# A change to a kernel

A Trainium2 kernel in Tile for eight cores. Each change is traced through the code before it is run; then its result is given, and at the end why.

## The inputs

From the reference program:

~~~python
kernel_name = 'mk_hybrid_d1_jaxref_r8_ee8180'
~~~

The reference program's inputs, by name, type and shape, before any split over the cores:

~~~text
L0_attn_a_x: bfloat16 [16, 256, 128]
L0_attn_a_Wq: bfloat16 [128, 128]
L0_attn_a_bq: bfloat16 [128]
L0_attn_a_Wk: bfloat16 [128, 128]
L0_attn_a_bk: bfloat16 [128]
L0_attn_a_Wv: bfloat16 [128, 128]
L0_attn_a_bv: bfloat16 [128]
L0_attn_a_Wp: bfloat16 [128, 128]
L0_attn_a_bp: bfloat16 [128]
L0_attn_b_Wq: bfloat16 [128, 128]
L0_attn_b_bq: bfloat16 [128]
L0_attn_b_Wk: bfloat16 [128, 128]
L0_attn_b_bk: bfloat16 [128]
L0_attn_b_Wv: bfloat16 [128, 128]
L0_attn_b_bv: bfloat16 [128]
L0_attn_b_Wo: bfloat16 [128, 128]
L0_attn_b_bo: bfloat16 [128]
L0_attn_b_rel_emb: bfloat16 [257, 8]
L0_ffn_gate_weight: bfloat16 [8, 128]
L0_ffn_w1: bfloat16 [8, 512, 128]
L0_ffn_b1: bfloat16 [8, 512]
L0_ffn_w2: bfloat16 [8, 128, 512]
L0_ffn_b2: bfloat16 [8, 128]
~~~

## The kernel

This version passes the check below. Lines that stand in the diff are not repeated here, as marked.

~~~python
# ... lines 1 to 44 stand in the diff
        ps = es.enter_context(tc.psum_pool(name="ps", bufs=2))
# ... lines 46 to 206 stand in the diff
                PE.transpose(t[0:8, k * 128:k * 128 + 128], rel[:, k], ident)
            V.tensor_copy(R[:, 128:385], t[0:8, 0:257])
# ... lines 209 to 338 stand in the diff
~~~

## The check

Each version is built for the chip and then run in the instruction-level simulator with its race detector on. The run must end, and the outputs must be finite and agree with the reference within bounds. A version can fail by a data race, a semaphore race, a deadlock, NaN or inf, wrong values, a read of memory that it has not written, or a refusal by the build. The simulator fills memory that was never written with NaN and refuses most reads of bytes that still belong to an earlier tile. Tile gives a tile its slot at its first write; tiles of one tag take their slots in the order in which the code first writes them, while other ready work may be reordered; a deadlock over slots is found when the kernel is built.

## Change 1, to the kernel above

~~~diff
--- before.py
+++ after.py
@@ -1,44 +1,46 @@
+import contextlib
+from statistics import NormalDist
 import numpy as np
 import ml_dtypes
 import concourse.bass as bass
 import concourse.tile as tile
 from concourse import mybir
 F32 = mybir.dt.float32
+I32 = mybir.dt.int32
 BF = mybir.dt.bfloat16
 ALU = mybir.AluOpType
 ACTF = mybir.ActivationFunctionType
 AX = mybir.AxisListType
+PEE = mybir.EngineType.PE
 GROUP = [list(range(8))]
 KTH = 4 * 128 * 6
 NALL = 16 * 256 * 8
-ROUNDS = 10
+ROUNDS = 4
 SCALE = 8.0 ** -0.5
+ZK = NormalDist().inv_cdf(KTH / NALL)
+DENS = NALL * NormalDist().pdf(ZK)
 def input_shard_spec():
     return {"L0_attn_a_x": (("core_a", "core_b", "hbm"), None, None)}
-def _consts():
-    c = {}
-    p = np.arange(128)
-    c["ident"] = np.eye(128)
-    c["maskh"] = (p[:, None] // 8 == np.arange(16)[None, :])
-    c["maskp"] = ((p[:, None] % 32) // 8 == np.arange(4)[None, :])
-    c["dsel"] = (p[:, None] % 8 == p[None, :] % 8)
-    c["maskt"] = (p[:, None] // 8 == np.arange(512)[None, :] % 16)
-    s = np.zeros((128, 248))
-    s[np.arange(8), 120 + np.arange(8)] = 1.0
-    c["selb"] = s
-    c["ones"] = np.ones((128, 128))
+def _table(c):
     offs, o = {}, 0
     for k, v in c.items():
         offs[k] = (o, o + v.shape[1])
         o += v.shape[1]
     return np.concatenate([np.asarray(v, np.float32) for v in c.values()], axis=1).astype(ml_dtypes.bfloat16), offs
+def _consts():
+    p = np.arange(128)
+    a = {"ident": np.eye(128), "maskp": (p[:, None] % 32) // 8 == np.arange(4)[None, :],
+         "maskq": (p[:, None] % 64) // 8 == np.arange(8)[None, :], "ones": np.ones((128, 128))}
+    s = np.zeros((128, 184))
+    s[np.arange(8), 56 + np.arange(8)] = 1.0
+    s[np.arange(8), 120 + np.arange(8)] = 1.0
+    return _table(a), _table({"selb": s})
 def kernel(tc, ins, outs):
     nc = tc.nc
     V, S, G, PE, SY = nc.vector, nc.scalar, nc.gpsimd, nc.tensor, nc.sync
     out = outs[0]
-    carr, coff = _consts()
+    (car, coff), (car2, coff2) = _consts()
     I = {k[3:]: v for k, v in ins.items()}
-    import contextlib
     with contextlib.ExitStack() as es:
         sb = es.enter_context(tc.sbuf_pool(name="sb", bufs=1))
         wk = es.enter_context(tc.sbuf_pool(name="wk", bufs=2))
@@ -46,161 +48,229 @@
         def T(shape, dt, name):
             return sb.tile(shape, dt, name=name)
         def big():
-            return ps.tile([128, 1024], F32, tag="big", name="big", bufs=3)
+            return ps.tile([128, 1024], F32, tag="big", name="big", bufs=2)
+        def acc():
+            return ps.tile([128, 512], F32, tag="acc", name="acc", bufs=2)
         def sm(dt=F32):
             return ps.tile([128, 512 if dt == F32 else 1024], dt, tag="sm", name="sm", bufs=2)
-        xb = T([128, 4, 128], BF, "xb")
-        SY.dma_start(out=xb[:], in_=I["attn_a_x"][:, :, :].rearrange("b (i p) c -> p (b i) c", p=128))
-        wa = T([128, 4, 128], BF, "wa")
-        for n, k in enumerate(["Wq", "Wk", "Wv", "Wp"]):
-            SY.dma_start(out=wa[:, n], in_=I["attn_a_" + k][:, :])
-        cst = T([128, carr.shape[1]], BF, "cst")
-        S.dma_start(out=cst[:], in_=nc.inline_tensor(carr, name="ctab")[:, :])
+        def row(v):
+            return v[:].rearrange("(o c) -> o c", o=1)
+        xb = T([128, 2, 2, 128], BF, "xb")
+        SY.dma_start(out=xb[:].rearrange("p b i c -> p b (i c)"), in_=I["attn_a_x"][:, :, :].rearrange("b (p i) c -> p b (i c)", i=2))
+        cst = T([128, car.shape[1]], BF, "cst")
+        G.dma_start(out=cst[:], in_=nc.inline_tensor(car, name="ctab")[:, :])
         C = {k: cst[:, a:b] for k, (a, b) in coff.items()}
         ident = C["ident"]
-        rows = T([64, 128], BF, "rows")
-        V.memset(rows[:], 0.0)
-        S.dma_start(out=rows[0:32, :], in_=I["ffn_b1"][:, :].rearrange("e (j p) -> (e j) p", p=128))
-        rn = ["attn_a_bq", "attn_a_bk", "attn_a_bv", "attn_b_bq", "attn_b_bk", "attn_b_bv"]
-        for n, k in enumerate(rn):
-            S.dma_start(out=rows[32 + n:33 + n, :], in_=I[k][:].rearrange("(o c) -> o c", o=1))
+        wa = T([128, 4, 128], BF, "wa")
+        rowa = T([3, 128], BF, "rowa")
+        for n, k in enumerate(["Wq", "Wk"]):
+            SY.dma_start(out=wa[:, n], in_=I["attn_a_" + k][:, :])
+        for n, k in enumerate(["bq", "bk", "bv"]):
+            SY.dma_start(out=rowa[n:n + 1, :], in_=row(I["attn_a_" + k]))
+        for n, k in enumerate(["Wv", "Wp"]):
+            SY.dma_start(out=wa[:, 2 + n], in_=I["attn_a_" + k][:, :])
+        w2T = T([128, 4, 1024], BF, "w2T")
+        SY.dma_start_transpose(out=w2T[:], in_=I["ffn_w2"][:, :, :].rearrange("e d h -> (e d) h"))
         prow = T([1, 2, 128], BF, "prow")
-        S.dma_start(out=prow[:, 0], in_=I["attn_a_bp"][:].rearrange("(o c) -> o c", o=1))
-        S.dma_start(out=prow[:, 1], in_=I["attn_b_bo"][:].rearrange("(o c) -> o c", o=1))
+        SY.dma_start(out=prow[:, 0], in_=row(I["attn_a_bp"]))
+        rowb = T([35, 128], BF, "rowb")
+        SY.dma_start(out=rowb[0:32, :], in_=I["ffn_b1"][:, :].rearrange("e (j p) -> (e j) p", p=128))
+        for n, k in enumerate(["bq", "bk", "bv"]):
+            SY.dma_start(out=rowb[32 + n:33 + n, :], in_=row(I["attn_b_" + k]))
+        gw = T([8, 128], BF, "gw")
+        SY.dma_start(out=gw[:], in_=I["ffn_gate_weight"][:, :])
+        w1n = T([128, 32, 128], BF, "w1n")
+        for q in range(4):
+            SY.dma_start(out=w1n[:, 8 * q:8 * q + 8], in_=I["ffn_w1"][2 * q:2 * q + 2, :, :].rearrange("e (j p) d -> p (e j) d", p=128))
+        cs2 = T([128, car2.shape[1]], BF, "cs2")
+        SY.dma_start(out=cs2[:], in_=nc.inline_tensor(car2, name="ctab2")[:, :])
+        selb = cs2[:, coff2["selb"][0]:coff2["selb"][1]]
         wb = T([128, 4, 128], BF, "wb")
         for n, k in enumerate(["Wq", "Wk", "Wv", "Wo"]):
             SY.dma_start(out=wb[:, n], in_=I["attn_b_" + k][:, :])
-        gw = T([8, 128], BF, "gw")
-        SY.dma_start(out=gw[:], in_=I["ffn_gate_weight"][:, :])
         rel = T([128, 3, 8], BF, "rel")
         V.memset(rel[:, 2], 0.0)
         SY.dma_start(out=rel[:, 0:2], in_=I["attn_b_rel_emb"][0:256, :].rearrange("(k p) d -> p k d", p=128))
         SY.dma_start(out=rel[0:1, 2], in_=I["attn_b_rel_emb"][256:257, :])
+        SY.dma_start(out=prow[:, 1], in_=row(I["attn_b_bo"]))
         b2c = T([128, 8, 128], BF, "b2c")
-        G.dma_start(out=b2c[:], in_=I["ffn_b2"][:, :].flatten().rearrange("(o f) -> o f", o=1).broadcast_to([128, 1024]).rearrange("p (e d) -> p e d", e=8))
-        w1T = T([128, 4096], BF, "w1T")
-        w2T = T([128, 4, 1024], BF, "w2T")
-        SY.dma_start_transpose(out=w1T[:].rearrange("p (o r) -> p o r", o=1), in_=I["ffn_w1"][:, :, :].rearrange("e h d -> (e h) d"))
-        SY.dma_start_transpose(out=w2T[:], in_=I["ffn_w2"][:, :, :].rearrange("e d h -> (e d) h"))
+        SY.dma_start(out=b2c[:], in_=I["ffn_b2"][:, :].flatten().rearrange("(o f) -> o f", o=1).broadcast_to([128, 1024]).rearrange("p (e d) -> p e d", e=8))
         S.preload_act_table_set("natural_log_exp_and_others")
-        sgn = T([128, 4, 128], BF, "sgn")
-        S.activation(sgn[:], wa[:], ACTF.Sign)
-        alp = T([128, 4], F32, "alp")
-        V.tensor_reduce(out=alp[:], in_=wa[:], axis=AX.X, op=ALU.add, apply_absolute_value=True)
-        V.tensor_scalar(alp[:], alp[:], 1.0 / 128, None, ALU.mult)
-        V.tensor_scalar(sgn[:, 3], sgn[:, 3], alp[:, 3:4], None, ALU.mult)
-        waT = T([128, 4, 128], BF, "waT")
-        t = sm(BF)
-        for n in range(4):
-            PE.transpose(t[:, n * 128:(n + 1) * 128], sgn[:, n], ident)
-        V.tensor_copy(waT[:].rearrange("p a b -> p (a b)"), t[:, 0:512])
-        brow = T([128, 64], F32, "brow")
-        t = sm(BF)
-        PE.transpose(t[:, 0:64], rows[:], ident[0:64, 0:64])
-        V.tensor_copy(brow[:], t[:, 0:64])
-        bcol = {k: brow[:, 32 + n:33 + n] for n, k in enumerate(rn)}
-        def layernorm(x, nm):
-            st = T([128, 4, 6], F32, nm + "st")
-            mv = T([128, 4, 2], F32, nm + "mv")
-            rs = T([128, 4], F32, nm + "rs")
-            xn = T([128, 4, 128], BF, nm + "xn")
-            xnT = T([128, 512], BF, nm + "xnT")
-            for i in range(4):
+        def rsqrt(out_ap, var_ap, nm):
+            n = var_ap.shape[-1]
+            v = T([128, n], F32, nm + "v")
+            y = T([128, n], F32, nm + "y")
+            h = T([128, n], F32, nm + "h")
+            V.tensor_scalar(v[:], var_ap, 1e-5, None, ALU.add)
+            V.tensor_scalar(y[:].bitcast(I32), v[:].bitcast(I32), 1, None, ALU.logical_shift_right)
+            V.tensor_scalar(y[:].bitcast(I32), y[:].bitcast(I32), -1, 0x5F375A00, ALU.mult, ALU.add)
+            for it in range(2):
+                V.scalar_tensor_tensor(out=h[:], in0=y[:], scalar=-0.5, in1=y[:], op0=ALU.mult, op1=ALU.mult)
+                V.tensor_tensor(out=h[:], in0=h[:], in1=v[:], op=ALU.mult)
+                V.scalar_tensor_tensor(out=out_ap if it == 1 else y[:], in0=h[:], scalar=1.5, in1=y[:], op0=ALU.add, op1=ALU.mult)
+        epst = T([128, 1], F32, "epst")
+        V.memset(epst[:], 1e-5)
+        def layernorm(x, nm, aug=False, perm=False, on_act=False):
+            st = T([128, 2, 6], F32, nm + "st")
+            mv = T([128, 2, 2], F32, nm + "mv")
+            rs = T([128, 2], F32, nm + "rs")
+            xn = T([128, 2, 128], BF, nm + "xn")
+            xnT = T([128, 256], BF, nm + "xnT")
+            c0 = 1 if aug else 0
+            if aug:
+                G.memset(xn[:, :, 0:1], 1.0)
+            for i in range(2):
                 V.bn_stats(st[:, i], x[:, i])
-            for i in range(4):
+            for i in range(2):
                 V.bn_aggr(mv[:, i], st[:, i])
-            V.tensor_scalar(rs[:], mv[:, :, 1], 1e-5, None, ALU.add)
-            S.activation(rs[:], rs[:], ACTF.Ln)
-            S.activation(rs[:], rs[:], ACTF.Exp, scale=-0.5)
-            t = sm(BF)
-            for i in range(4):
-                V.tensor_scalar(xn[:, i], x[:, i], mv[:, i, 0:1], rs[:, i:i + 1], ALU.subtract, ALU.mult)
+            if on_act:
+                S.activation(rs[:], mv[:, :, 1], ACTF.Ln, bias=epst[:])
+                S.activation(rs[:], rs[:], ACTF.Exp, scale=-0.5)
+            else:
+                rsqrt(rs[:], mv[:, :, 1], nm)
+            t = sm(BF)
+            for i in range(2):
+                V.tensor_scalar(xn[:, i, c0:], x[:, i, c0:], mv[:, i, 0:1], rs[:, i:i + 1], ALU.subtract, ALU.mult)
                 PE.transpose(t[:, i * 128:(i + 1) * 128], xn[:, i], ident)
-            V.tensor_copy(xnT[:], t[:, 0:512])
+            if perm:
+                V.tensor_copy(xnT[:].rearrange("c (p i) -> c i p", i=2), t[:, 0:256].rearrange("c (i p) -> c i p", i=2))
+            else:
+                V.tensor_copy(xnT[:], t[:, 0:256])
             return xnT
-        def make_v(xnT, wT, vaug):
-            t = sm()
-            for i in range(4):
-                PE.matmul(t[:, i * 128:(i + 1) * 128], lhsT=xnT[:, i * 128:(i + 1) * 128], rhs=wT, start=True, stop=True)
-            V.tensor_copy(vaug[:, :, :, 0:8], t[:].rearrange("p (i h d) -> p i h d", i=4, h=16))
-        def finish_attn(y_ps, b, yT_ps, nm):
+        zst = T([128, 8], F32, "zst")
+        def finish_attn(y_ps, k, nm):
             yv = y_ps[:].rearrange("p (i h e) -> p i h e", i=2, h=16)
-            rz = T([128, 2, 16], F32, nm + "rz%d" % b)
-            yn = T([128, 2, 128], BF, nm + "yn%d" % b)
+            rz = T([128, 2, 16], F32, nm + "rz")
+            yn = T([128, 2, 128], BF, nm + "yn")
             V.reciprocal(rz[:], yv[:, :, :, 8])
             for i in range(2):
                 V.tensor_tensor(out=yn[:, i].rearrange("p (h d) -> p h d", h=16), in0=yv[:, i, :, 0:8],
                                 in1=rz[:, i].unsqueeze(2).broadcast_to([128, 16, 8]), op=ALU.mult)
-            for i in range(2):
-                PE.transpose(yT_ps[:, (2 * b + i) * 128:(2 * b + i + 1) * 128], yn[:, i], ident)
+            V.tensor_reduce(out=zst[:, 2 * k:2 * k + 1], in_=yv[:, :, :, 8], axis=AX.XY, op=ALU.max)
+            V.tensor_reduce(out=zst[:, 2 * k + 1:2 * k + 2], in_=rz[:], axis=AX.XY, op=ALU.max)
+            t = sm(BF)
+            for i in range(2):
+                PE.transpose(t[:, i * 128:(i + 1) * 128], yn[:, i], ident)
+            return t
         def proj(yT, wT, prow_ap, x, nm):
             t = sm()
-            PE.matmul(t[:], lhsT=C["ones"][0:1, :], rhs=prow_ap.unsqueeze(1).broadcast_to([1, 4, 128]), start=True, stop=False)
-            for i in range(4):
-                PE.matmul(t[:, i * 128:(i + 1) * 128], lhsT=yT[:, i * 128:(i + 1) * 128], rhs=wT, start=False, stop=(i == 3))
-            x2 = T([128, 4, 128], F32, nm)
-            V.tensor_tensor(out=x2[:].rearrange("p a b -> p (a b)"), in0=t[:], in1=x[:].rearrange("p a b -> p (a b)"), op=ALU.add)
+            PE.matmul(t[:, 0:256], lhsT=C["ones"][0:1, :], rhs=prow_ap.unsqueeze(1).broadcast_to([1, 2, 128]), start=True, stop=False)
+            for i in range(2):
+                PE.matmul(t[:, i * 128:(i + 1) * 128], lhsT=yT[:, i * 128:(i + 1) * 128], rhs=wT, start=False, stop=(i == 1))
+            x2 = T([128, 2, 128], F32, nm)
+            V.tensor_tensor(out=x2[:].rearrange("p a b -> p (a b)"), in0=t[:, 0:256], in1=x.rearrange("p a b -> p (a b)"), op=ALU.add)
             return x2
-        def attn_a(x):
-            xnT = layernorm(x, "la")
-            qT = T([128, 512], BF, "qTa")
-            kT = T([128, 512], BF, "kTa")
-            tq = sm()
-            PE.matmul(tq[:], lhsT=waT[:, 0], rhs=xnT[:], start=True, stop=True)
-            V.tensor_scalar(qT[:], tq[:], alp[:, 0:1], bcol["attn_a_bq"], ALU.mult, ALU.add)
-            tk = sm()
-            PE.matmul(tk[:], lhsT=waT[:, 1], rhs=xnT[:], start=True, stop=True)
-            V.tensor_scalar(kT[:], tk[:], alp[:, 1:2], bcol["attn_a_bk"], ALU.mult, ALU.add)
-            km = T([128, 4, 512], BF, "kma")
+        sgn = T([128, 4, 128], BF, "sgn")
+        alp = T([128, 4], F32, "alp")
+        waT = T([128, 4, 128], BF, "waT")
+        bca = T([128, 4], F32, "bca")
+        am = T([128, 4], F32, "am")
+        bm = T([128, 4], F32, "bm")
+        def prep_qk():
+            for n in range(2):
+                S.activation(sgn[:, n], wa[:, n], ACTF.Sign)
+                V.tensor_reduce(out=alp[:, n:n + 1], in_=wa[:, n], axis=AX.X, op=ALU.add, apply_absolute_value=True)
+            V.tensor_scalar(alp[:, 0:2], alp[:, 0:2], 1.0 / 128, None, ALU.mult)
+            t = sm(BF)
+            for n in range(2):
+                PE.transpose(t[:, n * 128:(n + 1) * 128], sgn[:, n], ident)
+            S.copy(waT[:, 0:2].rearrange("p a b -> p (a b)"), t[:, 0:256])
+            t = sm(BF)
+            PE.transpose(t[:, 0:3], rowa[:], ident[0:3, 0:3])
+            V.tensor_copy(bca[:, 0:3], t[:, 0:3])
+            V.tensor_scalar(am[:], C["maskp"], alp[:, 1:2], None, ALU.mult)
+            V.tensor_scalar(bm[:], C["maskp"], bca[:, 1:2], None, ALU.mult)
+        def prep_vp():
+            S.activation(sgn[:, 2:4], wa[:, 2:4], ACTF.Sign)
+            V.tensor_reduce(out=alp[:, 2:4], in_=wa[:, 2:4], axis=AX.X, op=ALU.add, apply_absolute_value=True)
+            V.tensor_scalar(alp[:, 2:4], alp[:, 2:4], 1.0 / 128, None, ALU.mult)
+            V.tensor_scalar(sgn[:, 3], sgn[:, 3], alp[:, 3:4], None, ALU.mult)
+            t = sm(BF)
+            for n in range(2):
+                PE.transpose(t[:, n * 128:(n + 1) * 128], sgn[:, 2 + n], ident)
+            V.tensor_copy(waT[:, 2:4].rearrange("p a b -> p (a b)"), t[:, 0:256])
+        A = {}
+        def attn_a_qk(b, on_act):
+            xnT = layernorm(xb[:, b], "la%d" % b, on_act=on_act)
+            qT = T([128, 256], BF, "qTa%d" % b)
+            km = T([128, 4, 256], BF, "kma%d" % b)
+            t = sm()
+            PE.matmul(t[:, 0:256], lhsT=waT[:, 0], rhs=xnT[:], start=True, stop=True)
+            PE.matmul(t[:, 256:512], lhsT=waT[:, 1], rhs=xnT[:], start=True, stop=True)
+            if on_act:
+                S.activation(qT[:], t[:, 0:256], ACTF.Identity, bias=bca[:, 0:1], scale=alp[:, 0:1])
+            else:
+                V.tensor_scalar(qT[:], t[:, 0:256], alp[:, 0:1], bca[:, 0:1], ALU.mult, ALU.add)
             for p in range(4):
-                V.tensor_scalar(km[:, p], kT[:], C["maskp"][:, p:p + 1], None, ALU.mult)
-            vaug = T([128, 4, 16, 9], BF, "vauga")
+                V.tensor_scalar(km[:, p], t[:, 256:512], am[:, p:p + 1], bm[:, p:p + 1], ALU.mult, ALU.add)
+            A[b] = (qT, km, make_v(xnT, waT[:, 2], "vauga%d" % b))
+        def make_v(xnT, wT, nm):
+            vaug = T([128, 2, 16, 9], BF, nm)
             G.memset(vaug[:, :, :, 8:9], 1.0)
-            make_v(xnT, waT[:, 2], vaug)
-            yT = T([128, 512], BF, "yTa")
-            for b in range(2):
-                y_ps = sm()
-                for p in range(4):
-                    for rr in range(2):
-                        s_ps = big()
-                        sv = s_ps[:].rearrange("p (r s t) -> p r s t", r=2, s=2)
-                        for st in range(2):
-                            for r2 in range(2):
-                                r = rr * 2 + r2
-                                PE.matmul(sv[:, r2, st], lhsT=km[32 * r:32 * r + 32, p, b * 256 + st * 128:b * 256 + st * 128 + 128],
-                                          rhs=qT[32 * r:32 * r + 32, b * 256:b * 256 + 256], start=True, stop=True)
-                        pt = wk.tile([128, 2, 2, 256], BF, name="pta", bufs=3)
-                        S.activation(pt[:].rearrange("p r s t -> p (r s t)"), s_ps[:], ACTF.Exp, scale=SCALE)
+            t = sm()
+            for i in range(2):
+                PE.matmul(t[:, i * 128:(i + 1) * 128], lhsT=xnT[:, i * 128:(i + 1) * 128], rhs=wT, start=True, stop=True)
+            V.tensor_copy(vaug[:, :, :, 0:8], t[:, 0:256].rearrange("p (i h d) -> p i h d", i=2, h=16))
+            return vaug
+        def attn_a_core(b):
+            qT, km, vaug = A[b]
+            y_ps = acc()
+            for p in range(4):
+                for rr in range(2):
+                    s_ps = big()
+                    sv = s_ps[:].rearrange("p (r s t) -> p r s t", r=2, s=2)
+                    for st in range(2):
                         for r2 in range(2):
-                            h = (rr * 2 + r2) * 4 + p
-                            for tt in range(2):
-                                o = y_ps[:, tt * 256 + h * 16:tt * 256 + h * 16 + 9]
-                                for st in range(2):
-                                    PE.matmul(o, lhsT=pt[:, r2, st, tt * 128:tt * 128 + 128], rhs=vaug[:, b * 2 + st, h],
-                                              start=(st == 0), stop=(st == 1))
-                yT_ps = sm(BF)
-                finish_attn(y_ps, 0, yT_ps, "fa%d" % b)
-                V.tensor_scalar(yT[:, b * 256:b * 256 + 256], yT_ps[:, 0:256], alp[:, 2:3], bcol["attn_a_bv"], ALU.mult, ALU.add)
-            return proj(yT, waT[:, 3], prow[:, 0], x, "x1")
+                            r = rr * 2 + r2
+                            PE.matmul(sv[:, r2, st], lhsT=km[32 * r:32 * r + 32, p, st * 128:st * 128 + 128],
+                                      rhs=qT[32 * r:32 * r + 32, :], start=True, stop=True)
+                    pt = wk.tile([128, 2, 2, 256], BF, name="pta", bufs=3)
+                    S.activation(pt[:].rearrange("p r s t -> p (r s t)"), s_ps[:], ACTF.Exp, scale=SCALE)
+                    for r2 in range(2):
+                        h = (rr * 2 + r2) * 4 + p
+                        for tt in range(2):
+                            o = y_ps[:, tt * 256 + h * 16:tt * 256 + h * 16 + 9]
+                            for st in range(2):
+                                PE.matmul(o, lhsT=pt[:, r2, st, tt * 128:tt * 128 + 128], rhs=vaug[:, st, h],
+                                          start=(st == 0), stop=(st == 1))
+            return y_ps
+        def attn_a_out(b, y_ps):
+            t = finish_attn(y_ps, b, "fa%d" % b)
+            yT = T([128, 256], BF, "yTa%d" % b)
+            V.tensor_scalar(yT[:], t[:, 0:256], alp[:, 2:3], bca[:, 2:3], ALU.mult, ALU.add)
+            return proj(yT, waT[:, 3], prow[:, 0], xb[:, b], "x1_%d" % b)
+        bcb = T([128, 35], F32, "bcb")
         wbT = T([128, 4, 128], BF, "wbT")
         gT = T([128, 8], BF, "gT")
-        wqr = T([128, 16, 16, 8], BF, "wqr")
-        bqr = T([128, 16], F32, "bqr")
-        gtab = T([128, 496], BF, "gtab")
+        gtab = T([128, 504], BF, "gtab")
+        w1T = T([128, 4096], BF, "w1T")
+        def prep_f():
+            t = sm(BF)
+            PE.transpose(t[:, 0:35], rowb[:], ident[0:35, 0:35])
+            V.tensor_copy(bcb[:], t[:, 0:35])
+            gwa = T([8, 128], BF, "gwa")
+            V.tensor_scalar(gwa[:], gw[:], gw[:, 0:1], None, ALU.subtract)
+            t = sm(BF)
+            PE.transpose(t[:, 0:8], gwa[:], ident[0:8, 0:8])
+            V.tensor_copy(gT[:], t[:, 0:8])
+            w1a = T([128, 32, 128], BF, "w1a")
+            V.tensor_copy(w1a[:, :, 0], bcb[:, 0:32])
+            for q in range(4):
+                e = slice(8 * q, 8 * q + 8)
+                G.tensor_tensor(out=w1a[:, e, 1:], in0=w1n[:, e, 1:], in1=w1n[:, e, 0:1].broadcast_to([128, 8, 127]), op=ALU.subtract)
+                t = sm(BF)
+                for k in range(8):
+                    PE.transpose(t[:, k * 128:(k + 1) * 128], w1a[:, 8 * q + k], ident)
+                V.tensor_copy(w1T[:, q * 1024:(q + 1) * 1024], t[:])
+        mqf = T([128, 8], F32, "mqf")
+        G.tensor_copy(mqf[:], C["maskq"])
+        selq = T([128, 16, 64], BF, "selq")
+        G.tensor_copy(selq[:].rearrange("p h (t d) -> p h t d", t=8), ident.rearrange("p (h d) -> p h d", h=16).unsqueeze(2).broadcast_to([128, 16, 8, 8]))
         def prep_b():
             t = sm(BF)
             for n in range(4):
                 PE.transpose(t[:, n * 128:(n + 1) * 128], wb[:, n], ident)
             V.tensor_copy(wbT[:].rearrange("p a b -> p (a b)"), t[:, 0:512])
-            G.tensor_copy(wqr[:], wbT[:, 0].rearrange("p (h d) -> p h d", h=16).unsqueeze(2).broadcast_to([128, 16, 16, 8]))
-            t = sm(BF)
-            PE.transpose(t[:, 0:8], gw[:], ident[0:8, 0:8])
-            V.tensor_copy(gT[:], t[:, 0:8])
-            bqm = T([128, 16], BF, "bqm")
-            V.tensor_scalar(bqm[:], C["maskh"], bcol["attn_b_bq"], None, ALU.mult)
-            t = sm()
-            PE.matmul(t[:, 0:16], lhsT=C["dsel"], rhs=bqm[:], start=True, stop=True)
-            V.tensor_copy(bqr[:], t[:, 0:16])
             t = sm(BF)
             R = T([8, 512], BF, "Rtab")
             for k in range(3):
@@ -209,130 +279,193 @@
             V.tensor_copy(R[:, 0:128], R[:, 128:129].broadcast_to([8, 128]))
             V.tensor_copy(R[:, 385:512], R[:, 384:385].broadcast_to([8, 127]))
             t = sm()
-            for k in range(16):
-                PE.matmul(t[:, 0:496], lhsT=C["selb"][0:8, 120 - 8 * k:248 - 8 * k], rhs=R[:, 16 - k:16 - k + 496], start=(k == 0), stop=(k == 15))
-            V.tensor_copy(gtab[:], t[:, 0:496])
-        def attn_b(x):
-            xnT = layernorm(x, "lb")
-            qT = T([128, 512], BF, "qTb")
-            kT = T([128, 512], BF, "kTb")
-            tq = sm()
-            PE.matmul(tq[:], lhsT=wbT[:, 0], rhs=xnT[:], start=True, stop=True)
-            V.tensor_scalar(qT[:], tq[:], bcol["attn_b_bq"], None, ALU.add)
-            tk = sm()
-            PE.matmul(tk[:], lhsT=wbT[:, 1], rhs=xnT[:], start=True, stop=True)
-            V.tensor_scalar(kT[:], tk[:], bcol["attn_b_bk"], None, ALU.add)
-            qh = T([128, 16, 512], BF, "qh")
-            for h in range(16):
-                V.tensor_scalar(qh[:, h], qT[:], C["maskh"][:, h:h + 1], None, ALU.mult)
-            qt = T([128, 16, 512], BF, "qt")
-            for h in range(16):
+            for k in range(8):
+                PE.matmul(t[:, 0:504], lhsT=selb[0:8, 56 - 8 * k:184 - 8 * k], rhs=R[:, 8 - k:512 - k], start=(k == 0), stop=(k == 7))
+            V.tensor_copy(gtab[:], t[:, 0:504])
+        def attn_b_prep(b, x, on_act):
+            xnT = layernorm(x[:], "lb%d" % b, perm=True)
+            qT = T([128, 256], BF, "qTb%d" % b)
+            kT = T([128, 256], BF, "kTb%d" % b)
+            t = sm()
+            PE.matmul(t[:, 0:256], lhsT=wbT[:, 0], rhs=xnT[:], start=True, stop=True)
+            PE.matmul(t[:, 256:512], lhsT=wbT[:, 1], rhs=xnT[:], start=True, stop=True)
+            if on_act:
+                S.activation(qT[:], t[:, 0:256], ACTF.Identity, bias=bcb[:, 32:33])
+            else:
+                V.tensor_scalar(qT[:], t[:, 0:256], bcb[:, 32:33], None, ALU.add)
+            V.tensor_scalar(kT[:], t[:, 256:512], bcb[:, 33:34], None, ALU.add)
+            qm = T([128, 8, 256], BF, "qm%d" % b)
+            qt = T([128, 8, 32, 8], BF, "qt%d" % b)
+            for j in range(8):
+                m = mqf[:, j:j + 1]
+                if on_act and j % 2 == 0:
+                    S.activation(qm[:, j], qT[:], ACTF.Copy, scale=m)
+                else:
+                    V.tensor_scalar(qm[:, j], qT[:], m, None, ALU.mult)
+            for hf in range(2):
                 t = big()
-                PE.matmul(t[:, 0:512], lhsT=wqr[:, h].rearrange("p a b -> p (a b)"), rhs=xnT[:], start=True, stop=True)
-                V.scalar_tensor_tensor(out=qt[:, h], in0=t[:, 0:512], scalar=bqr[:, h:h + 1], in1=C["maskt"], op0=ALU.add, op1=ALU.mult)
-            vaug = T([128, 4, 16, 9], BF, "vaugb")
-            G.memset(vaug[:, :, :, 8:9], 1.0)
-            make_v(xnT, wbT[:, 2], vaug)
-            yT = T([128, 512], BF, "yTb")
-            for b in range(2):
-                P = wk.tile([128, 2, 16, 256], BF, name="ptb", bufs=2)
-                for g2 in range(4):
+                tv = t[:].rearrange("p (j a t) -> p j a t", j=8, a=16)
+                for j in range(8):
+                    for r in range(2):
+                        PE.matmul(t[64 * r:64 * r + 64, j * 128:j * 128 + 128], lhsT=selq[:, 8 * r + j], rhs=qT[:, hf * 128:hf * 128 + 128], start=True, stop=True)
+                V.tensor_tensor(out=qt[:, :, 16 * hf:16 * hf + 16], in0=tv, in1=C["maskq"].unsqueeze(1).unsqueeze(1).broadcast_to([128, 8, 16, 8]), op=ALU.mult)
+            vaug = make_v(xnT, wbT[:, 2], "vaugb%d" % b)
+            return kT, qm, qt, vaug
+        def attn_b_core(b, kT, qm, qt, vaug):
+            P = wk.tile([128, 2, 16, 256], BF, name="ptb", bufs=2)
+            for g2 in range(4):
+                for st in range(2):
+                    s_ps = big()
+                    sv = s_ps[:].rearrange("p (r j t) -> p r j t", r=2, j=8)
+                    for r in range(2):
+                        PE.matmul(sv[:, r], lhsT=kT[64 * r:64 * r + 64, st * 128:st * 128 + 128], rhs=qm[64 * r:64 * r + 64, :, g2 * 64:g2 * 64 + 64], start=True, stop=False)
+                    for aa in range(8):
+                        a = g2 * 8 + aa
+                        u0 = st * 128 - 8 * a + 248
+                        for r in range(2):
+                            PE.matmul(sv[:, r, :, 8 * aa:8 * aa + 8], lhsT=gtab[64 * r:64 * r + 64, u0:u0 + 128],
+                                      rhs=qt[64 * r:64 * r + 64, :, a], start=False, stop=(aa == 7))
+                    S.activation(P[:, st, :, g2 * 64:g2 * 64 + 64], s_ps[:].rearrange("p (h t) -> p h t", h=16), ACTF.Exp, scale=SCALE)
+            Pv = P[:].rearrange("p s h (t i) -> p s h t i", i=2)
+            y_ps = acc()
+            for tt in range(2):
+                for h in range(16):
+                    o = y_ps[:, tt * 256 + h * 16:tt * 256 + h * 16 + 9]
                     for st in range(2):
-                        s_ps = big()
-                        for gg in range(2):
-                            t0 = (g2 * 2 + gg) * 32
-                            bank = s_ps[:, gg * 512:gg * 512 + 512].rearrange("p (h t) -> p h t", h=16)
-                            PE.matmul(bank, lhsT=kT[:, b * 256 + st * 128:b * 256 + st * 128 + 128], rhs=qh[:, :, b * 256 + t0:b * 256 + t0 + 32], start=True, stop=False)
-                            for hf in range(2):
-                                tt0 = t0 + 16 * hf
-                                u0 = st * 128 - tt0 + 240
-                                PE.matmul(bank[:, :, 16 * hf:16 * hf + 16], lhsT=gtab[:, u0:u0 + 128],
-                                          rhs=qt[:, :, b * 256 + tt0:b * 256 + tt0 + 16], start=False, stop=(hf == 1))
-                        S.activation(P[:, st, :, g2 * 64:g2 * 64 + 64].rearrange("p h (g t) -> p g h t", g=2),
-                                     s_ps[:].rearrange("p (g h t) -> p g h t", g=2, h=16), ACTF.Exp, scale=SCALE)
-                y_ps = sm()
-                for tt in range(2):
-                    for h in range(16):
-                        o = y_ps[:, tt * 256 + h * 16:tt * 256 + h * 16 + 9]
-                        for st in range(2):
-                            PE.matmul(o, lhsT=P[:, st, h, tt * 128:tt * 128 + 128], rhs=vaug[:, b * 2 + st, h], start=(st == 0), stop=(st == 1))
-                yT_ps = sm(BF)
-                finish_attn(y_ps, 0, yT_ps, "fb%d" % b)
-                V.tensor_scalar(yT[:, b * 256:b * 256 + 256], yT_ps[:, 0:256], bcol["attn_b_bv"], None, ALU.add)
-            return proj(yT, wbT[:, 3], prow[:, 1], x, "x3")
-        def ffn(x, nm):
-            xnT = layernorm(x, nm)
-            L = T([128, 4, 8], F32, nm + "L")
-            t = sm()
-            for i in range(4):
-                PE.matmul(t[:, i * 8:i * 8 + 8], lhsT=xnT[:, i * 128:(i + 1) * 128], rhs=gT[:], start=True, stop=True)
-            V.tensor_copy(L[:].rearrange("p a b -> p (a b)"), t[:, 0:32])
-            A = T([128, 8, 32], F32, nm + "A")
-            with tc.collective(replica_groups=GROUP, shared_outs=[A[:]], sems=1) as cc:
+                        PE.matmul(o, lhsT=Pv[:, st, h, :, tt], rhs=vaug[:, st, h], start=(st == 0), stop=(st == 1))
+            return y_ps
+        def attn_b_out(b, y_ps, x):
+            t = finish_attn(y_ps, 2 + b, "fb%d" % b)
+            yT = T([128, 256], BF, "yTb%d" % b)
+            V.tensor_scalar(yT[:], t[:, 0:256], bcb[:, 34:35], None, ALU.add)
+            return proj(yT, wbT[:, 3], prow[:, 1], x[:], "x3_%d" % b)
+        onesf = T([128, 128], F32, "onesf")
+        G.memset(onesf[:], 1.0)
+        class FFN:
+            def __init__(self, nm):
+                self.nm = nm
+                self.Aall = T([128, 2, 8, 16], F32, nm + "A")
+                self.L = T([128, 2, 16], F32, nm + "L")
+                self.Y = T([128, 2, 8, 2, 128], BF, nm + "Y")
+                self.xnT, self.x = [None, None], [None, None]
+            def head(self, b, x):
+                self.x[b] = x
+                self.xnT[b] = xnT = layernorm(x[:], self.nm + "l%d" % b, aug=True)
+                t = sm()
+                for i in range(2):
+                    PE.matmul(t[:, i * 8:i * 8 + 8], lhsT=xnT[:, i * 128:(i + 1) * 128], rhs=gT[:], start=True, stop=True)
+                V.tensor_copy(self.L[:, b], t[:, 0:16])
+                with tc.collective(replica_groups=GROUP, shared_outs=[self.Aall[:, b]], sems=1) as cc:
+                    (recv,) = cc.sems
+                    cc.remote_dma_broadcast_einops(self.Aall[:, b], self.L[:, b], remote_sem=recv, repeat="R p f -> S p R f")
+                    cc.wait_inc(recv, 16, acquire=[self.Aall[:, b]])
+            def estimate(self):
+                nm = self.nm
+                Ah = self.Aall[:, 0].rearrange("p r f -> p (r f)")
+                mo = T([128, 2], F32, nm + "mo")
+                st = T([128, 6], F32, nm + "mst")
+                mv = T([128, 2], F32, nm + "mmv")
+                V.bn_stats(st[:], Ah)
+                V.bn_aggr(mv[:], st[:])
+                V.tensor_copy(mo[:, 0:1], mv[:, 0:1])
+                V.scalar_tensor_tensor(out=mo[:, 1:2], in0=mv[:, 0:1], scalar=mv[:, 0:1], in1=mv[:, 1:2], op0=ALU.mult, op1=ALU.add)
+                t = sm()
+                PE.matmul(t[:, 0:2], lhsT=onesf[:], rhs=mo[:], start=True, stop=True)
+                m = T([128, 2], F32, nm + "m")
+                V.tensor_scalar(m[:], t[:, 0:2], 1.0 / 128, None, ALU.mult)
+                var = T([128, 1], F32, nm + "var")
+                mm = T([128, 1], F32, nm + "mm")
+                V.tensor_tensor(out=mm[:], in0=m[:, 0:1], in1=m[:, 0:1], op=ALU.mult)
+                V.tensor_tensor(out=var[:], in0=m[:, 1:2], in1=mm[:], op=ALU.subtract)
+                rs = T([128, 1], F32, nm + "srs")
+                rsqrt(rs[:], var[:], nm + "s")
+                sd = T([128, 1], F32, nm + "sd")
+                V.tensor_tensor(out=sd[:], in0=rs[:], in1=var[:], op=ALU.mult)
+                self.t0 = T([128, 3], F32, nm + "t0")
+                self.ng = T([128, 2], F32, nm + "ng")
+                V.scalar_tensor_tensor(out=self.t0[:, 0:1], in0=sd[:], scalar=ZK, in1=m[:, 0:1], op0=ALU.mult, op1=ALU.add)
+                V.tensor_scalar(self.ng[:, 0:1], sd[:], -1.0 / DENS, None, ALU.mult)
+                V.tensor_scalar(self.ng[:, 1:2], sd[:], -2.0 / DENS, None, ALU.mult)
+                for r in range(2):
+                    self.newton(Ah, KTH // 256, self.ng[:, 1:2], self.t0[:, r:r + 1], self.t0[:, r + 1:r + 2])
+            def newton(self, src, k, ng, t0, t1):
+                scr = wk.tile([128, 256], BF, name="scr")
+                cn = wk.tile([128, 1], BF, name="cn")
+                with nc.allow_low_precision("integers up to 256 are exact in bf16"):
+                    V.tensor_scalar(scr[:, 0:src.shape[-1]], src, t0, -k, ALU.is_lt, ALU.add, accum_out=cn[:])
+                t = sm()
+                PE.matmul(t[:, 0:1], lhsT=C["ones"], rhs=cn[:], start=True, stop=True)
+                V.scalar_tensor_tensor(out=t1, in0=t[:, 0:1], scalar=ng, in1=t0, op0=ALU.mult, op1=ALU.add)
+            def select(self):
+                Af = self.Aall[:].rearrange("p a b c -> p (a b c)")
+                thr = T([128, ROUNDS], F32, self.nm + "thr")
+                for r in range(ROUNDS):
+                    self.newton(Af, KTH // 128, self.ng[:, 0:1], thr[:, r - 1:r] if r else self.t0[:, 2:3], thr[:, r:r + 1])
+                gt = self.gt = T([128, 32], F32, self.nm + "gt")
+                Lf = self.L[:].rearrange("p a b -> p (a b)")
+                V.scalar_tensor_tensor(out=gt[:], in0=Lf, scalar=thr[:, ROUNDS - 1:ROUNDS], in1=Lf, op0=ALU.is_ge, op1=ALU.mult)
+            def experts(self, b, es):
+                for e in es:
+                    h_ps = big()
+                    for j in range(4):
+                        PE.matmul(h_ps[:, j * 256:j * 256 + 256], lhsT=w1T[:, e * 512 + j * 128:e * 512 + j * 128 + 128], rhs=self.xnT[b][:], start=True, stop=True)
+                    ht = wk.tile([128, 4, 256], BF, name="ht", bufs=4)
+                    S.activation(ht[:].rearrange("p a b -> p (a b)"), h_ps[:], ACTF.Gelu_apprx_tanh)
+                    y_ps = acc()
+                    for i in range(2):
+                        for j in range(4):
+                            PE.matmul(y_ps[:, i * 128:i * 128 + 128], lhsT=ht[:, j, i * 128:i * 128 + 128], rhs=w2T[:, j, e * 128:e * 128 + 128], start=(j == 0), stop=(j == 3))
+                    V.tensor_tensor(out=self.Y[:, b, e], in0=y_ps[:, 0:256].rearrange("p (i d) -> p i d", i=2), in1=b2c[:, e].unsqueeze(1).broadcast_to([128, 2, 128]), op=ALU.add)
+            def gate(self, b, dst):
+                D = T([128, 2, 8, 128], BF, self.nm + "D%d" % b)
+                t = sm()
+                for i in range(2):
+                    for e in range(8):
+                        eng = G if e % 3 == 2 else V
+                        c = b * 16 + i * 8 + e
+                        eng.tensor_scalar(D[:, i, e], ident, self.gt[:, c:c + 1], None, ALU.mult)
+                    for e in range(8):
+                        PE.matmul(t[:, i * 128:i * 128 + 128], lhsT=D[:, i, e], rhs=self.Y[:, b, e, i], start=(e == 0), stop=(e == 7))
+                V.tensor_tensor(out=dst, in0=t[:, 0:256].rearrange("p (i d) -> p i d", i=2), in1=self.x[b][:], op=ALU.add)
+        prep_qk()
+        attn_a_qk(0, True)
+        prep_vp()
+        y = attn_a_core(0)
+        attn_a_qk(1, False)
+        prep_f()
+        x10 = attn_a_out(0, y)
+        f1, f2 = FFN("f1"), FFN("f2")
+        f1.head(0, x10)
+        y = attn_a_core(1)
+        f1.estimate()
+        x11 = attn_a_out(1, y)
+        f1.head(1, x11)
+        f1.select()
+        prep_b()
+        x2 = [T([128, 2, 128], F32, "x2_%d" % b) for b in range(2)]
+        f1.experts(0, range(8))
+        f1.experts(1, range(4))
+        f1.gate(0, x2[0][:])
+        pb0 = attn_b_prep(0, x2[0], True)
+        f1.experts(1, range(4, 8))
+        f1.gate(1, x2[1][:])
+        y = attn_b_core(0, *pb0)
+        pb1 = attn_b_prep(1, x2[1], False)
+        x30 = attn_b_out(0, y, x2[0])
+        f2.head(0, x30)
+        y = attn_b_core(1, *pb1)
+        f2.estimate()
+        x31 = attn_b_out(1, y, x2[1])
+        f2.head(1, x31)
+        f2.select()
+        f2.experts(0, range(8))
+        f2.experts(1, range(8))
+        for b in range(2):
+            ob = T([128, 2, 128], BF, "ob%d" % b)
+            f2.gate(b, ob[:])
+            ev = T([128, 8, 256], BF, "ev%d" % b)
+            with tc.collective(replica_groups=GROUP, shared_outs=[ev[:]], sems=1) as cc:
                 (recv,) = cc.sems
-                inc = cc.remote_dma_broadcast_einops(A[:], L[:].rearrange("p a b -> p (a b)"), remote_sem=recv, repeat="R p f -> S p R f")
-                cc.wait_inc(recv, 16, acquire=[A[:]])
-            Af = A[:].rearrange("p a b -> p (a b)")
-            ab = T([128, 1], F32, nm + "ab")
-            V.tensor_reduce(out=ab[:], in_=Af, axis=AX.X, op=ALU.add, apply_absolute_value=True)
-            onesf = T([128, 128], F32, nm + "onesf")
-            G.memset(onesf[:], 1.0)
-            t = sm()
-            PE.matmul(t[:, 0:1], lhsT=onesf[:], rhs=ab[:], start=True, stop=True)
-            lo = T([128, ROUNDS + 1], F32, nm + "lo")
-            wq = T([128, ROUNDS], F32, nm + "wq")
-            step = T([128, 3], F32, nm + "step")
-            V.tensor_scalar(lo[:, 0:1], t[:, 0:1], -1.0001 / KTH, None, ALU.mult)
-            W = 1.0001 / KTH + 1.0001 / (NALL - KTH + 1)
-            for r in range(ROUNDS):
-                V.tensor_scalar(wq[:, r:r + 1], t[:, 0:1], W * 4.0 ** -(r + 1), None, ALU.mult)
-            scr = T([128, 256], BF, nm + "scr")
-            for r in range(ROUNDS):
-                th = wk.tile([128, 3], F32, name="th")
-                cn = wk.tile([128, 3], BF, name="cn")
-                nn = wk.tile([128, 1], F32, name="nn")
-                s3 = wk.tile([128, 3], F32, name="s3")
-                for j in range(3):
-                    V.tensor_scalar(th[:, j:j + 1], wq[:, r:r + 1], float(j + 1), lo[:, r:r + 1], ALU.mult, ALU.add)
-                with nc.allow_low_precision("counts up to 256 are exact in bf16"):
-                    for j in range(3):
-                        V.tensor_scalar(scr[:], Af, th[:, j:j + 1], None, ALU.is_lt, ALU.add, accum_out=cn[:, j:j + 1])
-                t = sm()
-                PE.matmul(t[:, 0:3], lhsT=C["ones"], rhs=cn[:], start=True, stop=True)
-                V.tensor_scalar(s3[:], t[:, 0:3], float(KTH) - 0.5, None, ALU.is_lt, ALU.add, accum_out=nn[:])
-                V.scalar_tensor_tensor(out=lo[:, r + 1:r + 2], in0=nn[:], scalar=wq[:, r:r + 1], in1=lo[:, r:r + 1], op0=ALU.mult, op1=ALU.add)
-            gt = T([128, 4, 8], F32, nm + "gt")
-            V.scalar_tensor_tensor(out=gt[:].rearrange("p a b -> p (a b)"), in0=L[:].rearrange("p a b -> p (a b)"), scalar=lo[:, ROUNDS:ROUNDS + 1],
-                                   in1=L[:].rearrange("p a b -> p (a b)"), op0=ALU.is_ge, op1=ALU.mult)
-            Y = T([128, 8, 4, 128], F32, nm + "Y")
-            for e in range(8):
-                ht = wk.tile([128, 4, 512], BF, name="ht", bufs=3)
-                for jj in range(2):
-                    h_ps = big()
-                    for j2 in range(2):
-                        j = jj * 2 + j2
-                        PE.matmul(h_ps[:, j2 * 512:j2 * 512 + 512], lhsT=w1T[:, e * 512 + j * 128:e * 512 + j * 128 + 128], rhs=xnT[:], start=True, stop=True)
-                        S.activation(ht[:, j], h_ps[:, j2 * 512:j2 * 512 + 512], ACTF.Gelu_apprx_tanh, bias=brow[:, e * 4 + j:e * 4 + j + 1])
-                y_ps = sm()
-                for i in range(4):
-                    for j in range(4):
-                        PE.matmul(y_ps[:, i * 128:i * 128 + 128], lhsT=ht[:, j, i * 128:i * 128 + 128], rhs=w2T[:, j, e * 128:e * 128 + 128], start=(j == 0), stop=(j == 3))
-                V.tensor_tensor(out=Y[:, e], in0=y_ps[:].rearrange("p (i d) -> p i d", i=4), in1=b2c[:, e].unsqueeze(1).broadcast_to([128, 4, 128]), op=ALU.add)
-            x2 = T([128, 4, 128], F32, nm + "x2")
-            for i in range(4):
-                for e in range(8):
-                    V.scalar_tensor_tensor(out=x2[:, i], in0=Y[:, e, i], scalar=gt[:, i, e:e + 1], in1=x[:, i] if e == 0 else x2[:, i], op0=ALU.mult, op1=ALU.add)
-            return x2
-        x1 = attn_a(xb)
-        prep_b()
-        x2 = ffn(x1, "f1")
-        x3 = attn_b(x2)
-        x4 = ffn(x3, "f2")
-        ob = T([128, 4, 128], BF, "ob")
-        V.tensor_copy(ob[:].rearrange("p a b -> p (a b)"), x4[:].rearrange("p a b -> p (a b)"))
-        ev = T([128, 8, 512], BF, "ev")
-        with tc.collective(replica_groups=GROUP, shared_outs=[ev[:]], sems=1) as cc:
-            (recv,) = cc.sems
-            cc.remote_dma_broadcast_einops(ev[:], ob[:].rearrange("p a b -> p (a b)"), remote_sem=recv, repeat="R p f -> S p R f")
-            cc.wait_inc(recv, 16, acquire=[ev[:]])
-        SY.dma_start(out=out[:, :, :].rearrange("(r b) (i p) c -> p (r b i) c", r=8, p=128), in_=ev[:].rearrange("p r (m c) -> p (r m) c", c=128))
+                cc.remote_dma_broadcast_einops(ev[:], ob[:].rearrange("p a b -> p (a b)"), remote_sem=recv, repeat="R p f -> S p R f")
+                cc.wait_inc(recv, 16, acquire=[ev[:]])
+            SY.dma_start(out=out[:, :, :].rearrange("(r b) (p i) c -> b p r (i c)", b=2, i=2)[b], in_=ev[:])
~~~

### Trace

1. The diff, in order.
 - Constants: `ROUNDS` 10 to 4, new `ZK`, `DENS`; two inline tables `car`, `car2`.
 - PSUM tags: `big` to 2 bufs, new `acc` with 2, `sm` stays at 2.
 - Loads: `xb` becomes `[128,2,2,128]` with `(p i)` tokens; new `rowa`, `rowb`, `w1n`, `cs2`; w1 loses its DMA transpose.
 - Helpers: `rsqrt`, `layernorm` with `aug`/`perm`, `finish_attn`, `proj`, `zst`.
 - Attention A splits into `prep_qk`, `prep_vp`, `attn_a_qk`, `attn_a_core`, `attn_a_out`; `waT` is filled in halves.
 - `prep_f`, `mqf`, `selq`, `prep_b` and attention B with a 504-column `gtab`.
 - Class `FFN`: half collectives, Newton selection, gating by matmul.
 - A new driver sequence, with two output collectives.

2. PSUM room. `big` is 1024 fp32, 4 KiB, two banks; two bufs take 4 banks. `acc` takes 2 and `sm` takes 2. The sum is 8, which is what the Trainium skill gives under PSUM.

3. Are slots held in a cycle? `attn_a_qk` writes its first `sm`, reads it into `qT` and `km`, then `make_v` takes another. `y = attn_a_core(0)` holds one `acc` until `attn_a_out(0, y)`; `attn_a_core(1)` takes the second, and the experts' tiles come after both readers. No tile needs a later tile of its own tag before its release, so no slot cycle is seen.

4. Token order. `"b (p i) c -> p b (i c)"` puts token 2p+i at partition p, slot i. Attention A keeps columns i*128+p for queries, keys and values alike, and has no position term, so it is consistent. Attention B with `perm=True` writes column 2p+i, natural order; `Pv[:, st, h, :, tt]` takes queries 2t+tt, so rows return to (p, i). The output store uses the same `(p i)` split.

5. Relative table. Window `selb[0:8, 56 - 8 * k:184 - 8 * k]` has ones at m = 8k+d and m = 64+8k+d. For k=0 it spans 56:184, for k=7 it spans 0:128; the table is 184 wide. So `gtab[64r+8k+d, u] = R[d, 8-k+u]`. With `u0 = st * 128 - 8 * a + 248`: a=31, st=0 gives 0; a=0, st=1 gives 376, ending at 504. The R index becomes 256 + s − T, the same as the former 16−k+u with 240. The bounds and the values agree.

6. Row tiles in one bank. In `attn_b_core`, half r uses partitions 64r to 64r+63 and bank r of `s_ps`; the first matmul covers all 512 columns with `start=True`, and the eight `gtab` matmuls stay in that bank and row tile. In `attn_a_core`, `sv[:, r2, st]` keeps bank r2 to row group `rr * 2 + r2`. No two row tiles meet in a bank.

7. Expansion of `qt`. `selq[:, 8 * r + j]` gives M=64 outputs at partitions 0 and 64; each has K=128 and none accumulates, so clearing bits harms nothing. The mask `maskq` keeps t = (p%64)//8, matching k of `gtab`.

8. Who writes each byte of the prepared weights first? The driver reads:
 `prep_qk()`
 `attn_a_qk(0, True)`
 `prep_vp()`
 `y = attn_a_core(0)`.
 `prep_qk` writes `alp[:, 0:2]`, `sgn[:, 0]`, `sgn[:, 1]`, and `S.copy(waT[:, 0:2].rearrange("p a b -> p (a b)"), t[:, 0:256])`. It leaves `waT[:, 2]` and `waT[:, 3]` untouched. It also writes `bca`, `am` and `bm`.

9. What does `attn_a_qk(0, True)` read? The query and key projections use `waT[:, 0]` and `waT[:, 1]`, both written. The bias and scale `bca[:, 0:1]`, `alp[:, 0:1]` and the four columns of `am`, `bm` are written as well. Its last line is `A[b] = (qT, km, make_v(xnT, waT[:, 2], "vauga%d" % b))`.

10. Is that `make_v` call deferred? It is an ordinary call inside the tuple, so its instructions are traced there and then: `PE.matmul(t[:, i * 128:(i + 1) * 128], lhsT=xnT[...], rhs=wT, start=True, stop=True)` for i=0 and i=1, with `wT = waT[:, 2]`, 256 bytes per partition at byte offset 512 of the tile. The only writer of those bytes is `V.tensor_copy(waT[:, 2:4].rearrange("p a b -> p (a b)"), t[:, 0:256])` in `prep_vp`, traced after.

11. Could the scheduler move the writer ahead? Dependencies follow the order of the trace: the read of `waT[:, 2]` has no earlier write to wait for, and the later copy is a write after a read, so it waits for both matmuls. Reordering cannot turn it around. `waT` lies in pool `sb` with `bufs=1` under its own name, so nothing else fills it. In the old code one copy of `t[:, 0:512]` filled all four blocks before `attn_a` ran. The matmuls for b=0 therefore read bytes that nothing has written, on every schedule. For b=1, `attn_a_qk(1, False)` comes after `prep_vp` and is sound.

12. Consequence. The moving operand is the simulator's NaN fill; the products go to `t`, then to `vauga0`, then through `attn_a_core(0)` into `x10`. The cause is the unwritten read and the NaN is its trail.

13. Remaining reads, briefly. `gT`, `bcb` and `w1T` come from `prep_f`, traced before `f1.head` and the experts. `estimate` reads `Aall[:, 0]` after the first collective's wait. `t0` columns 0, 1, 2 are written in order before `select` reads column 2. `wbT` and `gtab` come from `prep_b` before `attn_b_prep`. `bca[:, 3]` is never written and never read. These hold.

14. Weighing. The one fault found, the read of `waT[:, 2]` before `prep_vp`, is certain and lies near the start of the run, ahead of any collective. Forecast: the run should stop on, or be spoiled by, a read of never-written memory, with NaN as its visible form.

Verdict before the run: it reads memory that it has not written, or goes out of bounds (chance of passing: 3 in 100).

### Result

The version read memory that it had not written, or went out of bounds.

~~~text
concourse.bass_interp.WorkerFailure: Worker process crashed during simulation: 1 (exit code 1), 2 (exit code 1), 3 (exit code 1), 4 (exit code 1), 5 (exit code 1), 6 (exit code 1), 7 (exit code 1), 8 (exit code 1)
Worker 1 raised RuntimeError: Attempt to read data for sbuf tensor waT_152 (id: 23) accessed memory that's uninitialized
(The other workers' errors are in this exception's `raised`, and on stderr.)
~~~

## Trying a fix

Steps 10 and 11 already found this fault. The message's `waT_152` is `waT`, whose block `waT[:, 2]` the call `attn_a_qk(0, True)` reads before `prep_vp` writes it; worker 1 quotes that read. `prep_vp()` has to be called first.

~~~diff
--- before.py
+++ after.py
@@ -429,6 +429,6 @@
                 V.tensor_tensor(out=dst, in0=t[:, 0:256].rearrange("p (i d) -> p i d", i=2), in1=self.x[b][:], op=ALU.add)
         prep_qk()
+        prep_vp()
         attn_a_qk(0, True)
-        prep_vp()
         y = attn_a_core(0)
         attn_a_qk(1, False)
~~~

With `prep_vp()` first, the copy into `waT[:, 2:4]` precedes both `make_v` calls, which then wait for it. `prep_vp` reads only `wa`, `sgn`, `alp` and `ident`, and releases its single `sm` tile after one copy, so no byte or slot is added. The remaining risk is a fault that the early stop hid, in the collectives, the Newton selection or attention B; trace steps 2 to 7 and 13 found none there. Chance of passing: 85 in 100.

The patched version passed the check.

The run confirms that `prep_vp()` before `attn_a_qk(0, True)` closes the fault, and that nothing behind it fails in the simulator; the patched version was not run on a chip. The sentence "worker 1 quotes that read" said too much: the message quotes only the name of the tensor. The patch cures the fault. It gives up the change's placing of `prep_vp` behind the first `attn_a_qk`. Calling `make_v` outside `attn_a_qk`, after `prep_vp()`, would be another place to mend.

## Why change 1 failed

The deciding rule is that dependencies follow the traced order, so in straight code, outside a run-time loop, a writer traced after a read can only wait for it and never feed it; by the stated check, a version can fail by a read of memory that it has not written. The old kernel copied all four blocks in one `V.tensor_copy(waT[:]...)` before `attn_a` ran.

A chip would be harmed too. By the code, the value projection of batch 0 would multiply by whatever SBUF held, giving wrong numbers; that is not run.

The trace in hindsight. Steps 8 to 11 decided it, and they hold. The message confirms the tile. It names neither the block nor the instruction, so block 2 and batch 0 follow from the code.

Step 12's path of NaN into `x10`, and step 14's "with NaN as its visible form", did not come about: the run stopped at the read itself, before any product.

Step 3 is loose on one point: the first `sm` tile that `attn_a_qk` writes is the one `layernorm` takes for its transposes, and the tile read into `qT` and `km` is the second. Its conclusion on slots stands, since `layernorm` copies its tile out before it returns.

Step 6 holds within each `s_ps`. Tiles that follow each other in one `big` slot are kept apart by the release of the earlier tile, which depends on all its accessors, the `S.activation` that reads it included.

The pass of the patched version bears out the closed doubts on slots, `gtab` bounds and `FFN` order in the simulator.

To carry over. When a preparation block is split into parts placed at different points of the driver, list for each helper called in between every slice it reads, nested calls included, and check that the part writing that slice is traced earlier.
